# A change to a kernel

A Trainium2 kernel in raw Bass. Each change is traced through the code before it is run; then its result is given, and at the end why.

## The inputs

From the reference program:

~~~python
kernel_name = 'mk_macaron_d2_jaxref_r8_16af80'
~~~

The reference program's inputs, by name, type and shape:

~~~text
L0_attn_x: float32 [4, 1024, 128]
L0_attn_Wqkv: float32 [384, 128]
L0_attn_Wout: float32 [128, 128]
L0_attn_bout: float32 [128]
L0_ffn_router_w: float32 [8, 128]
L0_ffn_expert_bias: float32 [8]
L0_ffn_w1: float32 [8, 256, 128]
L0_ffn_w3: float32 [8, 256, 128]
L0_ffn_w2: float32 [8, 128, 256]
L0_ffn_sw1: float32 [2, 256, 128]
L0_ffn_sw3: float32 [2, 256, 128]
L0_ffn_sw2: float32 [2, 128, 256]
L1_attn_in_proj_weight: float32 [3072, 128]
L1_attn_in_proj_bias: float32 [3072]
L1_attn_out_proj_weight: float32 [128, 1024]
L1_attn_out_proj_bias: float32 [128]
L1_ffn_w_gate: float32 [352, 128]
L1_ffn_w_up: float32 [352, 128]
L1_ffn_w_down: float32 [128, 352]
~~~

## The kernel

This version passes the check below. Parts that the changes do not touch are left out, as marked.

~~~python
import concourse.bass as bass
from concourse import mybir
from contextlib import ExitStack
F32 = mybir.dt.float32
F32R = mybir.dt.float32r
ALU = mybir.AluOpType
ACT = mybir.ActivationFunctionType
AX = mybir.AxisListType
P = 128
D = 128
NT = 32
QT = 4
W = QT * P
NW = NT // QT
# ... lines 15 to 33 left out
                @block.scalar
                def _(act):
                    for sem in self.sems[2::4]:
                        act.sem_clear(sem)
                @block.sync
                def _(sp):
                    for sem in self.sems[3::4]:
                        sp.sem_clear(sem)
        return self.stack.__exit__(*e)
    def sb(self, name, shape, dt=F32):
        return self.stack.enter_context(self.nc.sbuf_tensor(f"{self.name}_{name}", shape, dt))
    def ps(self, name, shape, dt=F32):
        return self.stack.enter_context(self.nc.psum_tensor(f"{self.name}_{name}", shape, dt))
    def sem(self, name):
        self.sems.append(self.stack.enter_context(self.nc.semaphore(f"{self.name}_{name}")))
        return self.sems[-1]
def need(engine, sem, n):
    if not isinstance(n, int) or n > 0:
        engine.wait_ge(sem, n)
def peeled(engine, n, body):
    body(0)
    with engine.Fori(1, n) as k:
        body(k)
def measure(nc, C, t):
    return nc.vector.bn_stats(C["stats"][:, t * 6:t * 6 + 6], C["X"][:, t * D:(t + 1) * D])
def emit_norm_statistics(nc, C, dve, act_sem, rstd_sem, step_sem, steps, mv, std, rstd, tmp, measured=False, meanwhile=None):
    n, stats = steps, C["stats"]
    if not measured:
        for t in range(NT):
            last = measure(nc, C, t)
        last.then_inc(step_sem, 1)
        n += 1
        dve.wait_ge(step_sem, n)
    for k in range(NT):
        last = nc.vector.bn_aggr(mv[:, 2 * k:2 * k + 2], stats[:, 6 * k:6 * k + 6])
    last.then_inc(step_sem, 1)
    n += 1
    dve.wait_ge(step_sem, n)
    mvv = mv[:, :].rearrange("p (t c) -> p t c", c=2)
    nc.vector.tensor_scalar(tmp[:, 0:NT], mvv[:, :, 1], EPS, None, ALU.add).then_inc(rstd_sem, 1)
    if meanwhile:
        meanwhile()
    dve.wait_ge(act_sem, 1)
    nc.vector.reciprocal(rstd[:, :], std[:, :]).then_inc(step_sem, 1)
    n += 1
    dve.wait_ge(step_sem, n)
    nc.vector.tensor_tensor(tmp[:, NT:2 * NT], rstd[:, :], rstd[:, :], ALU.mult).then_inc(step_sem, 1)
    n += 1
    dve.wait_ge(step_sem, n)
    nc.vector.tensor_tensor(tmp[:, NT:2 * NT], tmp[:, NT:2 * NT], tmp[:, 0:NT], ALU.mult).then_inc(step_sem, 1)
    n += 1
    dve.wait_ge(step_sem, n)
    nc.vector.tensor_scalar(tmp[:, NT:2 * NT], tmp[:, NT:2 * NT], -0.5, 1.5, ALU.mult, ALU.add).then_inc(step_sem, 1)
    n += 1
    dve.wait_ge(step_sem, n)
    nc.vector.tensor_tensor(rstd[:, :], rstd[:, :], tmp[:, NT:2 * NT], ALU.mult).then_inc(step_sem, 1)
    n += 1
    dve.wait_ge(step_sem, n)
    return n
class Steps:
    def __init__(self, engine, sem, base=0):
        self.engine, self.sem, self.base, self.n = engine, sem, base, 0
    def count(self, i):
        self.n += 1
        i.then_inc(self.sem, 1)
    def last_done(self):
        self.engine.wait_ge(self.sem, self.base + self.n)
    def done(self, i):
        self.count(i)
        self.last_done()
E_ROUTED, E_SHARED, HID = 8, 2, 256
E_ALL = E_ROUTED + E_SHARED
GU = 2 * HID
HC = HID // P
BIG = 3.0e38
TOKENS = NT * P
SLOT_TILES = 2 * NT + E_ROUTED
FULL_TILES = NT - E_ROUTED + 1
LAST_FIRST_TILE = NT + E_ROUTED - 1
SLOTS = SLOT_TILES * P
# ... lines 114 to 120 stand in the diff
        self.nc, self.d = nc, C["dram"]
        self.wh, self.wl = (s.sb(n, [P, E_ALL * GU], F32R) for n in ("wh", "wl"))
        self.w2 = s.sb("w2", [P, E_ALL * HC * D])
        self.rw, self.rb = s.sb("rw", [P, 32]), s.sb("rb", [P, E_ROUTED])
def keep_busy(nc, C, bank, n):
    for _ in range(n):
        nc.tensor.matmul(bank, C["identb"][:, :], C["after_query"][:, :], start=True, stop=True, skip_group_check=True)
def moe_stage(nc, C, name, Wt, turn, fp4=None):
    X, ident, xh, xl, rank = C["X"], C["ident"], C["xh"], C["xl"], C["rank"]
    wh, wl, w2, d = Wt.wh, Wt.wl, Wt.w2, C["dram"]
    y_dram, xs_dram = C["y_dram"], C["xs_dram"][turn]
    sent1, sent2, y_sent = C["sent1"], C["sent2"], C["y_sent"]
    HALF1 = 16 * (NT // 2) * (turn + 1)
    SENT = 16 * NT * (turn + 1)
    uses = lambda u: len(range(u, QUADS, RING))
    tiles_of = lambda q: min(QT, SLOT_TILES - q * QT)
    held = lambda u: sum(tiles_of(q) for q in range(u, QUADS, RING))
    landed = lambda u, n: 16 * (turn * held(u) + min(QT * n, held(u)))
    NCHUNK = E_SHARED * HC
    ND = NW * NCHUNK
# ... lines 141 to 154 stand in the diff
        left, left_tiles, from_first, to_last = (s.sb(n, [P, 8]) for n in ("left", "left_tiles", "from_first", "to_last"))
        bounds, owner = s.sb("bounds", [1, 3 * E_ROUTED]), s.sb("owner", [1, SLOT_TILES])
        OWNERS_AT, OWN = (12, 13, 14, 16), SLOT_TILES // 4
        own = s.sb("own", [1, SLOT_TILES], mybir.dt.int32)
        dest = s.sb("dest", [P, 2, NT], mybir.dt.int32)
        ones = s.sb("ones", [P, P])
        sg = [s.sb(f"sg{u}", [P, W]) for u in range(2)]
        h = [s.sb(f"h{u}", [P, W]) for u in range(2)]
        hT = [s.sb(f"hT{u}", [P, 2, HC, P]) for u in range(2)]
        xt = sg + h
        yT = s.sb("yT", [P, W])
        score_rows = [yT[:, :], hT[0][:, :, :, :].rearrange("p u c k -> p (u c k)")]
        router_zeroed, scores_kept, scores_turned = s.sem("router_zeroed"), s.sem("scores_kept"), s.sem("scores_turned")
        xq = [s.sb(f"xq{u}", [P, QT, ROW]) for u in range(RING)]
# ... lines 169 to 174 stand in the diff
        AHEAD = 3
        row_bank = lambda w: (tp[0][:, :], tp[1][:, :], gu[0][:, 0, :], gu[0][:, 1, :])[w % (AHEAD + 1)]
        score_bank = lambda half: gu[1][:, half, :]
        turned_scores = (pm, po)
        warm_table = s.sb("warm_table", [P, 1])
        PIECES, HIGH_AT, LOW_AT = 4, (9, 10, 11, 12), (15, 17, 19, 21)
        piece = lambda i: slice(i * E_ROUTED * GU // PIECES, (i + 1) * E_ROUTED * GU // PIECES)
        sgu_loaded = s.sem("sgu_loaded")
        gu_loaded, w2_loaded, router_loaded, tables_loaded, padded = (
            s.sem(x) for x in ("gu_loaded", "w2_loaded", "router_loaded", "tables_loaded", "padded"))
        w_high, w_low = s.sem("w_high"), s.sem("w_low")
        var_ready, std_ready, step = s.sem("var_ready"), s.sem("std_ready"), s.sem("step")
        xn_ready, xt_in_psum, high_ready, low_ready, routed, copied = (
            s.sem(x) for x in ("xn_ready", "xt_in_psum", "high_ready", "low_ready", "routed", "copied"))
        rstep, gap_ready, exp_ready, gates_ready, counted, summed, owners_ready, dest_ready = (
            s.sem(x) for x in ("rstep", "gap_ready", "exp_ready", "gates_ready", "counted", "summed", "owners_ready", "dest_ready"))
        ones_set, tagged, experts_set = s.sem("ones_set"), s.sem("tagged"), s.sem("experts_set")
        gate_ready, up_ready, silu_ready, h_ready, h_used, yT_ready, y_turned, x_updated = (
            s.sem(x) for x in ("gate_ready", "up_ready", "silu_ready", "h_ready", "h_used", "yT_ready", "y_turned", "x_updated"))
        xq_loaded = [s.sem(f"xq_loaded{u}") for u in range(RING)]
        q_turned, q_high, q_low, gu_ready, q_silu, q_h, h_turned, hT_kept, yq_ready, yq_kept = (
            s.sem(x) for x in ("q_turned", "q_high", "q_low", "gu_ready", "q_silu", "q_h", "h_turned", "hT_kept", "yq_ready", "yq_kept"))
        PARTS = 4
        back = [[s.sem(f"back{k}{u}") for u in range(PARTS)] for k in range(2)]
        first_added, added = s.sem("first_added"), s.sem("added")
        LAST_FIRST = LAST_FIRST_TILE // QT
        ADD_FIRST, BACK_AT = PAIRS - NW, LAST_FIRST + RING
        YB = [XN[:, :, :].rearrange("p t c -> p (t c)")[:, 0:NT * D], raw[:, 0:NT * D]]
        wide = lambda t: t[:, :].unsqueeze(2).to_broadcast([P, NT, 8])
        results = [po, tp[1]]
        TURN_AT = (25, 27)
        turned = lambda q: (pm, tp[1], tp[0])[min(q, 2)]
        if fp4:
            NB = (2 * 3 * P + INNER) // BLK
            fw = s.sb("fw", [P, NB * BLK])
            fwb = fw[:, :].rearrange("p (n b) -> p n b", b=BLK)
            fy, fm = (raw[:, u * NB * BLK:(u + 1) * NB * BLK].rearrange("p (n b) -> p n b", b=BLK) for u in range(2))
            fam, fsc, frs = (tot[:, :, :].rearrange("p e t -> p (e t)")[:, i * NB:(i + 1) * NB] for i in range(3))
            f_loaded, f_step, f_turned = s.sem("f_loaded"), s.sem("f_step"), s.sem("f_turned")
            F_FIRST, F_STEPS = 10, 8
        g_of, up_of = (lambda i: gu[0][:, i, :]), (lambda i: gu[1][:, i, :])
        with nc.Block() as block:
            @block.sync
            def _(sp):
                nr = E_ROUTED * GU
                sp.wait_ge(router_zeroed, 1)
                sp.dma_start(Wt.rw[:, 0:E_ROUTED], d["router_w"]).then_inc(router_loaded, 16)
                sp.dma_start(Wt.rb[:, :], d["router_b"].to_broadcast([P, E_ROUTED])).then_inc(router_loaded, 16)
                sp.dma_start(raw[:, nr:], d["sgu"]).then_inc(sgu_loaded, 16)
                sp.dma_start(raw[:, 0:nr], d["gu"]).then_inc(gu_loaded, 16)
                for dst, src in ((before[:, :], "c_before"), (slot_ids[:, :], "c_slot_ids"),
                                 (ids[:, :, :].rearrange("p k t -> p (k t)"), "c_ids"), (restart[:, :], "c_restart")):
                    sp.dma_start(dst, d[src]).then_inc(tables_loaded, 16)
                sp.dma_start(w2[:, E_ROUTED * HC * D:], d["sw2"]).then_inc(w2_loaded, 16)
                sp.dma_start(w2[:, 0:E_ROUTED * HC * D], d["w2"]).then_inc(w2_loaded, 16)
                sp.dma_start(xs_dram, d["c_pad"]).then_inc(padded, 16)
                def load_back(k, parts=range(PARTS)):
                    for part in parts:
                        c = slice(part * NT * D // PARTS, (part + 1) * NT * D // PARTS)
                        sp.dma_start(YB[k][:, c], y_dram[k * TOKENS:(k + 1) * TOKENS, :].rearrange("(p t) c -> p (t c)", p=P)[:, c]).then_inc(back[k][part], 16)
                if fp4:
                    sp.wait_ge(w_low, 1 + PIECES)
                    sp.wait_ge(f_step, 1)
                    for i, n in enumerate(("w_gate", "w_up")):
                        for c, (a, k) in enumerate(IC):
                            o = (3 * i + c) * P
                            sp.dma_start(fw[0:k, o:o + P], d[n][a:a + k, :]).then_inc(f_loaded, 16)
                    sp.dma_start(fw[:, 6 * P:], d["w_down"]).then_inc(f_loaded, 16)
                for half in range(2):
                    sp.wait_ge(sent1[half], HALF1)
                for q in range(QUADS):
                    if q == FULL_TILES // QT:
# ... lines 247 to 258 stand in the diff
                    sp.wait_ge(f_step, 1 + F_STEPS)
                load_back(1)
            @block.gpsimd
            def _(pool):
                g_ = nc.gpsimd
                I32 = mybir.dt.int32
# ... lines 265 to 270 stand in the diff
                g_.tensor_scalar(to_last[:, :], rank[:, :], 1.0 * P, -1.0 * P, ALU.mult, ALU.add).then_inc(experts_set, 1)
                pool.wait_ge(tables_loaded, 64)
                g_.tensor_copy(XN[:, :, D:D + 1].bitcast(I32), ids[:, 0, :].unsqueeze(2)).then_inc(tagged, 1)
                g_.memset(XN[:, :, D + 1:D + 2], 1.0).then_inc(tagged, 1)
                pool.wait_ge(tagged, 2)
                pool.wait_ge(xn_ready, NT)
                pool.wait_ge(padded, 16)
                pool.wait_ge(dest_ready, 1)
                for half in range(2):
                    send(0, half, sent1[half])
                pool.wait_ge(gates_ready, 2)
                pool.wait_ge(dest_ready, 2)
                for half in range(2):
                    t = slice(half * NT // 2, (half + 1) * NT // 2)
                    pool.wait_ge(sent1[half], HALF1)
                    g_.tensor_copy(XN[:, t, D:D + 1].bitcast(I32), ids[:, 1, t].unsqueeze(2)).then_inc(tagged, 1)
                    g_.tensor_copy(XN[:, t, D + 1:D + 2], g2[:, t].unsqueeze(2)).then_inc(tagged, 1)
                    pool.wait_ge(tagged, 4 + 2 * half)
                    send(1, half, sent2)
                for j in range(SLOT_TILES):
                    q = j // QT
                    pool.wait_ge(yq_kept, j + 1)
                    pool.wait_ge(xq_loaded[q % RING], 16 * (q // RING + 1))
                    g_.indirect_dma_start(y_dram, bass.IndirectOffsetOnAxis(xq[q % RING][:, j % QT, D:D + 1].bitcast(I32), 0),
                                          yq[q % RING][:, j % QT, :], None).then_inc(y_sent[q % RING], 16)
            @block.tensor
            def _(pe):
                mm = nc.tensor.matmul
                def turn_rows(q):
                    pe.wait_ge(xq_loaded[q % RING], 16 * (q // RING + 1))
                    if q == 0:
                        pe.wait_ge(dest_ready, 2)
                    if q == 2:
                        pe.wait_ge(x_updated, NW)
                    if q > 2:
                        pe.wait_ge(q_low, q)
                    for j in range(tiles_of(q)):
                        last = nc.tensor.transpose(turned(q)[:, j * P:(j + 1) * P], xq[q % RING][:, j, 0:D], ident[:, :])
                    last.then_inc(q_turned, 1)
                def gate_up(r, es):
                    q = r // 2
                    pe.wait_ge(q_low, q + 1)
                    if r == 0:
                        pe.wait_ge(silu_ready, ND)
                        pe.wait_ge(w_low, 1 + PIECES)
                    if r == 1:
                        pe.wait_ge(h_ready, ND)
                    need(pe, q_h, r - 1)
                    for u in range(2):
                        c = slice((2 * (r % 2) + u) * P, (2 * (r % 2) + u + 1) * P)
                        for xv, wt, a, b in ((xqh, wh, True, False), (xql, wh, False, False), (xqh, wl, False, True)):
                            last = mm(gu[r % 2][:, u, :], xv[q % 2][:, c], wt[:, bass.ds(es[u] * GU, GU)], start=a, stop=b)
                    last.then_inc(gu_ready, 1)
                def turn_hidden(r):
                    pe.wait_ge(q_h, r + 1)
                    need(pe, hT_kept, r)
                    for u in range(2):
                        for c in range(HC):
                            o = (u * HC + c) * P
                            last = nc.tensor.transpose(pm[:, o:o + P], h[r % 2][:, o:o + P], ident[:, :])
                    last.then_inc(h_turned, 1)
                def down(r, es):
                    pe.wait_ge(hT_kept, r + 1)
                    if r == 0:
                        pe.wait_ge(yT_ready, NW)
                    need(pe, yq_kept, 2 * (r - 1))
                    for u in range(2):
                        o = u * P
                        for c in range(HC):
                            last = mm(results[r % 2][:, o:o + P], hT[r % 2][:, u, c, :], w2[:, bass.ds(es[u] * (HC * D) + c * D, D)], start=(c == 0), stop=(c == HC - 1), skip_group_check=True)
                    last.then_inc(yq_ready, 1)
                def experts(r):
                    return [pe.value_load(own[0:1, 2 * r + u:2 * r + u + 1], min_val=0, max_val=E_ROUTED - 1) for u in range(2)]
                def shared_gate_up(n):
                    w, i = n // NCHUNK, n % NCHUNK
                    e, c = E_ROUTED + i // HC, i % HC
                    o = e * GU + c * P
                    xw = slice(w * W, (w + 1) * W)
                    need(pe, silu_ready, n - 1)
                    for wt, xv, a, b in ((wh, xh, True, False), (wh, xl, False, False), (wl, xh, False, True)):
# ... lines 351 to 356 left out
                def shared_down(n):
# ... lines 358 to 361 left out
                    o = (E_ROUTED * HC + i) * D
# ... lines 363 to 396 left out
                for n in range(ND):
# ... lines 398 to 402 left out
                    if n in (0, COUNT2):
# ... lines 404 to 407 left out
                        cv = (one1, one2)[k][:, :, :].rearrange("p t e -> p (t e)")
                        mm(pm[:, 0:NT * 8], ones[:, :], cv, start=True, stop=True, skip_group_check=True)
                        mm(pm[:, NT * 8:2 * NT * 8], before[:, :], cv, start=True, stop=True, skip_group_check=True).then_inc(summed, 1)
# ... lines 411 to 441 left out
            def _(act):
# ... lines 443 to 446 left out
                for w in range(NW):
# ... lines 448 to 455 left out
                    if w == 3:
                        act.wait_ge(sgu_loaded, 16)
                        c = slice(E_ROUTED * GU, E_ALL * GU)
# ... lines 459 to 469 left out
                def keep(j):
# ... lines 471 to 473 left out
                    if j % QT == 0:
                        need(act, y_sent[q % RING], landed(q % RING, q // RING))
                    a.activation(yq[q % RING][:, j % QT, :], results[r % 2][:, (j % 2) * P:(j % 2 + 1) * P], ACT.Copy,
                                 scale=xq[q % RING][:, j % QT, D + 1:D + 2]).then_inc(yq_kept, 1)
# ... lines 478 to 509 left out
            def _(dve):
# ... lines 511 to 520 left out
                def rest(w):
# ... lines 522 to 537 left out
                for w in range(NW):
                    rest(w)
                    if w + AHEAD < NW:
                        normalise(w + AHEAD)
                    if w == 5:
                        low_weights(slice(E_ROUTED * GU, E_ALL * GU), 1)
# ... lines 544 to 555 left out
                def largest(src, m, one, k):
                    st.done(v.tensor_reduce(m[:, :], src[:, :, :], AX.X, ALU.max))
                    st.done(v.tensor_tensor(eq[:, :, :], src[:, :, :], wide(m), ALU.is_equal))
                    st.done(v.tensor_tensor(eq[:, :, :], eq[:, :, :], rankv, ALU.mult))
                    st.done(v.tensor_reduce(r1[:, :], eq[:, :, :], AX.X, ALU.max))
                    v.tensor_tensor(one[:, :, :], eq[:, :, :], wide(r1), ALU.is_equal).then_inc(counted, 1)
                    dve.wait_ge(counted, k + 1)
                def order(k, hidden_at):
                    dve.wait_ge(summed, k + 1)
                    st.done(v.tensor_copy(tot[:, :, :], pm[:, 0:NT * 8].rearrange("p (t e) -> p e t", e=8)))
                    st.done(v.tensor_tensor_scan(incl[:, :], restart[:, :], tot[:, :, :].rearrange("p e t -> p (e t)"), 0.0, ALU.mult, ALU.add))
                    iv = incl[:, :].rearrange("p (e t) -> p e t", e=8)
                    st.count(v.tensor_tensor(pos[:, :, :], iv, tot[:, :, :], ALU.subtract))
# ... lines 569 to 585 left out
                    st.done(v.tensor_tensor(pos[:, :, :], pos[:, :, :], pm[:, NT * 8:2 * NT * 8].rearrange("p (t e) -> p e t", e=8), ALU.add))
                    st.done(v.tensor_tensor(tot[:, :, :], pos[:, :, :], each(limit), ALU.is_ge))
                    st.count(v.tensor_tensor(pos[:, :, :], pos[:, :, :], each(base), ALU.add))
                    st.done(v.tensor_tensor(tot[:, :, :], tot[:, :, :], each(step_up), ALU.mult))
                    st.done(v.tensor_tensor(pos[:, :, :], pos[:, :, :], tot[:, :, :], ALU.add))
                def position(one, p, k):
                    st.done(v.tensor_tensor(one[:, :, :], one[:, :, :], pos[:, :, :].rearrange("p e t -> p t e"), ALU.mult))
                    st.done(v.tensor_reduce(p[:, :], one[:, :, :], AX.X, ALU.add))
                    v.tensor_scalar(dest[:, k, :], p[:, :], 0.0, None, ALU.add).then_inc(dest_ready, 1)
                def make_room():
                    iv = incl[:, :].rearrange("p (e t) -> p e t", e=8)
# ... lines 597 to 600 left out
                def make_bounds():
                    e = lambda i: bounds[0:1, i * E_ROUTED:(i + 1) * E_ROUTED]
                    st.count(v.tensor_copy(e(0), cum[0][0:1, :]))
                    st.count(v.tensor_scalar(e(1), from_first[0:1, :], cum[0][0:1, 7:8], float(P), ALU.add, ALU.add))
                    st.done(v.tensor_scalar(e(2), cum[1][0:1, :], cum[0][0:1, 7:8], float(P * E_ROUTED), ALU.add, ALU.add))
                def owners(part):
                    c = slice(part * OWN, (part + 1) * OWN)
                    below = yq[part][0:1, :, :].rearrange("p j c -> p (j c)")[:, 0:OWN * 3 * E_ROUTED].rearrange("p (j e) -> p j e", e=3 * E_ROUTED)
                    st.done(v.tensor_tensor(below, bounds[:, :].unsqueeze(1).to_broadcast([1, OWN, 3 * E_ROUTED]),
                                            slot_ids[:, c].unsqueeze(2).to_broadcast([1, OWN, 3 * E_ROUTED]), ALU.is_le))
                    st.done(v.tensor_reduce(owner[:, c], below, AX.X, ALU.add))
                    if part == 3:
                        st.done(v.tensor_copy(own[:, :], owner[:, :]))
                        v.tensor_scalar(own[:, :], own[:, :], E_ROUTED - 1, None, ALU.bitwise_and).then_inc(owners_ready, 1)
                for half in range(2):
                    dve.wait_ge(scores_turned, half + 1)
                    st.done(v.tensor_tensor(L[:, half * NT // 2:(half + 1) * NT // 2, :].rearrange("p (g j) e -> p g j e", g=QT),
                                            turned_scores[half][:, :].rearrange("p (j g e) -> p g j e", j=QT, g=QT)[:, :, :, 0:E_ROUTED],
                                            Wt.rb[:, :].unsqueeze(1).unsqueeze(1).to_broadcast([P, QT, QT, E_ROUTED]), ALU.add))
                largest(L, m1, one1, 0)
                shared_hidden(0)
                st.done(v.tensor_scalar(L2[:, :, :], one1[:, :, :], -BIG, None, ALU.mult))
                st.done(v.tensor_tensor(L2[:, :, :], L2[:, :, :], L[:, :, :], ALU.add))
# ... lines 624 to 626 left out
                position(one1, p1, 0)
                make_room()
                shared_hidden(4)
                largest(L2, m2, one2, 1)
# ... lines 631 to 636 left out
                position(one2, p2, 1)
# ... lines 638 to 735 left out
NU = CH1 * NW
# ... lines 737 to 740 left out
def tail_stage(nc, C, name, Wt, out):
    X, ident, mask16, stats, d = C["X"], C["ident"], C["mask16"], C["stats"], C["dram"]
    wguT, wdT = Wt.wguT, Wt.wdT
    AHEAD = 12
# ... lines 745 to 762 left out
    L_S, L_TURN, L_PV, L_OUT = 1, 11, 12, 14
    spare = lambda T: T < AHEAD - 1 or T >= AHEAD + NU + L_PV
    HIGH_AT, LOW_AT = {1: 0, 3: 1, 4: 2}, {4: (0, 1), 5: (2, 3), 6: (4, 5), 7: (6, 7), 8: (8,), 9: (9,)}
    U = mybir.dt.uint32
    with Scope(nc, name) as s:
# ... lines 768 to 800 left out
        def gate_bank(n, j, c):
            return p4 if c and spare(2 * n + 2 + j) else gup
        def turn_bank(n, j):
            return p5 if j and spare(2 * n + 7) else tf
        with nc.Block() as block:
# ... lines 806 to 1219 left out
            def _(pool):
                g_ = nc.gpsimd
                st = Steps(pool, nroot)
                def inverse_root(k):
# ... lines 1224 to 1226 left out
                    st.count(g_.tensor_scalar(var[:, t], var[:, t], -0.5, None, ALU.mult))
                    st.done(g_.tensor_scalar(root[:, t], root[:, t], ROOT_SCALE, None, ALU.mult))
                    for turn in range(3):
                        st.done(g_.tensor_tensor(sq[:, t], root[:, t], root[:, t], ALU.mult))
                        st.done(g_.tensor_tensor(sq[:, t], sq[:, t], var[:, t], ALU.mult))
                        st.done(g_.tensor_scalar(sq[:, t], sq[:, t], 1.5, None, ALU.add))
                        op = g_.tensor_tensor((rstd if turn == 2 else root)[:, t], sq[:, t], root[:, t], ALU.mult)
                        if turn < 2 or centred:
                            st.done(op)
                    if centred:
                        st.done(g_.tensor_tensor(sq[:, t], means[:, t, 0], rstd[:, t], ALU.mult))
                        op = g_.tensor_scalar(shift[:, t], sq[:, t], -1.0, None, ALU.mult)
                    op.then_inc(scaled, 1)
                def negate(n):
                    u, c = n % 2, slice(0 if n - 2 in PAIR else HB, HB + XB if n in PAIR else HB)
                    pool.wait_ge(qstep, QSTEPS * (quantised(n) - 1) + 2)
                    g_.tensor_scalar(neg[u][:, c], sc[u][:, c], -1.0, None, ALU.mult).then_inc(neg_ready, 1)
                def scale_back(n):
# ... lines 1245 to 1247 left out
                    if n in PAIR:
                        need(pool, x_turned, NTH[n])
                        g_.tensor_tensor(q[:, HB:, :], y[u][:, HB:, :], over_block(neg[u][:, HB:]), ALU.mult).then_inc(xq_ready, 1)
                    if n - 2 in PAIR:
                        need(pool, h_turned, 2 * NTH[n - 2])
                        g_.tensor_tensor(q[:, 0:HB, :], y[u][:, 0:HB, :], over_block(neg[u][:, 0:HB]), ALU.mult).then_inc(hq_ready, 1)
                def low_weights(r):
# ... lines 1255 to 1259 left out
                    g_.tensor_tensor(piece(wl), piece(raw), piece(wh).bitcast(F32), ALU.subtract).then_inc(wl_ready, 1)
                def add_bias(w):
# ... lines 1262 to 1264 left out
                    g_.tensor_tensor(xs, xs, bo[:, :].unsqueeze(1).to_broadcast([P, QT, D]), ALU.add).then_inc(biased, 1)
                def expand(j):
# ... lines 1267 to 1270 left out
                    g_.tensor_tensor(pm[j % 2][:, :, :, :], Pn[:, h0:h0 + 8, :].unsqueeze(3).to_broadcast([P, 8, SEQ1, PER]),
                                     mask16[:, :].unsqueeze(1).unsqueeze(1).to_broadcast([P, 8, SEQ1, PER]), ALU.mult).then_inc(expanded, 1)
                for T in TICKS:
                    n, i, even = T // 2, T - AHEAD, T % 2 == 0
                    some = n in PAIR or n - 2 in PAIR
                    if T == 2:
                        pool.wait_ge(small_loaded, 64)
                        g_.tensor_copy(bvw[:, :, :], bv[:, :].unsqueeze(2).to_broadcast([P, CH1, P])).then_inc(spread, 1)
# ... lines 1279 to 1300 left out
def attention0_stage(nc, C, name, Wt):
# ... lines 1302 to 1305 left out
    with Scope(nc, name) as s:
# ... lines 1307 to 1310 left out
        RING = 3
        Q = [s.sb(f"Q{u}", [P, SEQ0], F32R) for u in range(2)]
        QK = [s.sb(f"QK{u}", [P, SEQ0], F32R) for u in range(RING)]
# ... lines 1314 to 1356 left out
        USES, MAXIMUM, EXPONENTIAL = [], 0, 1
# ... lines 1358 to 1376 left out
        with nc.Block() as block:
            @block.sync
            def _(sp):
                sp.dma_start(raw, d["qkv_w"]).then_inc(loaded, 16)
                sp.dma_start(bo, d["bout"].to_broadcast([P, D])).then_inc(bo_loaded, 16)
                def spread_keys(G, c, done):
                    for h in range(4):
                        r = slice(32 * h, 32 * h + 32)
                        sp.dma_start(KM[G % 2][r, h % 2, c].bitcast(F32), QK[G % RING][r, c].bitcast(F32)).then_inc(done, 16)
# ... lines 1386 to 1423 left out
            def _(pe):
# ... lines 1425 to 1446 left out
                def buffer_free(kind, G, n):
# ... lines 1448 to 1453 left out
                    if u >= 3:
                        before, g, k = USES[u - 3]
                        need(pe, *((maxed, NM * g + k + 1) if before == MAXIMUM else (exp_done, NE * g + k + 1)))
# ... lines 1457 to 1484 left out
                def exp_unit(G, e):
# ... lines 1486 to 1490 left out
                    for pair in range(2):
                        r = slice(64 * pair, 64 * pair + 64)
                        last = mm(b[:, 2 * pair:2 * pair + 2, 0:width * P], QK[G % RING][r, kt * P:(kt + 1) * P],
# ... lines 1494 to 1684 left out
            def _(dve):
                v = nc.vector
                def split(G, i, k):
                    need(dve, high_done, 4 * G + k + 1)
                    dst = Q[G % 2] if i // 2 else QK[G % RING]
                    if i // 2:
                        need(dve, st_ready, NE * (G - 2) + (NE0 if i % 2 else 0) + 1 if G >= 2 else 0)
                    else:
                        need(dve, st_ready, NE * (G - RING + 1))
# ... lines 1694 to 1787 left out
            def _(pool):
                g_ = nc.gpsimd
                def select(G, j, c):
                    need(pool, exp_done, NE * G + FIRST_OF[j] + 1)
                    blk = Pr[j % 4][:, :, c * P:(c + 1) * P]
                    g_.affine_select(blk, blk, [[0, 4], [1, P]], ALU.is_ge, 0.0, base=0, channel_multiplier=-1).then_inc(selected, 1)
                g_.memset(KM[0][:, 0, :].bitcast(F32), 0.0).then_inc(zeroed, 1)
                pool.wait_ge(xn_ready, NT)
                g_.memset(parts[:, :, :, :], -BIG).then_inc(ready, 1)
                g_.memset(V[:, :, :, DH0:DH0 + 1], 1.0).then_inc(ones_set, 1)
                g_.memset(mw[:, :, :, :].bitcast(F32), 0.0).then_inc(ready, 1)
                for buf in (QM[0], KM[1], QM[1]):
                    g_.memset(buf[:, :, :].bitcast(F32), 0.0).then_inc(zeroed, 1)
# ... lines 1801 to 1803 left out
                g_.tensor_tensor(xt, xt, bo.unsqueeze(1).to_broadcast([P, NT, D]), ALU.add).then_inc(biased, 1)
# ... lines 1805 to 1809 left out
def build(nc, d, out):
    with Scope(nc, "k") as s:
        BF16 = mybir.dt.bfloat16
        X = s.sb("X", [P, NT * D])
        C = dict(X=X, stats=s.sb("stats", [P, NT * 6]), ident=s.sb("ident", [P, P]), rank=s.sb("rank", [P, E_ROUTED]),
# ... lines 1815 to 1819 left out
        C["y_sent"] = [s.sem(f"y_sent{u}") for u in range(RING)]
# ... lines 1821 to 1857 left out
def kernel(**inputs):
# ... lines 1859 to 1874 left out
    after = np.where(p[None] > p[:, None], NEG, 0.0).astype(np.float32)
# ... lines 1876 to 1880 left out
    arrays = {
# ... lines 1882 to 1891 left out
        "c_rank": c(np.broadcast_to(np.arange(E_ROUTED, 0, -1, dtype=np.float32), (P, E_ROUTED))),
        "c_after_query": after, "c_rows": c(rows), "c_headmask": c((p[:, None] // 32 == np.arange(4)[None]).astype(np.float32)), "c_mask16": mask16,
        "c_before": (p[:, None] < p[None]).astype(np.float32), "c_slot_ids": (P * np.arange(SLOT_TILES, dtype=np.float32)).reshape(1, -1),
        "c_ids": c((p[:, None, None] * NT + t[None, None] + TOKENS * np.arange(2)[None, :, None]).reshape(P, -1).astype(np.float32)),
        "c_restart": c(np.broadcast_to((np.arange(E_ROUTED * NT) % NT > 0).astype(np.float32), (P, E_ROUTED * NT))), "c_pad": pad,
# ... lines 1897 to 1904 left out
~~~

## The check

Each version is built for the chip and then run in the instruction-level simulator with its race detector on. The run must end, and the outputs must be finite and agree with the reference within bounds. A version can fail by a data race, a semaphore race, a deadlock, NaN or inf, wrong values, a read of memory that it has not written, or a refusal by the build. The simulator fills memory that was never written with NaN and refuses most reads of bytes that still belong to an earlier tile.

## Change 1, to the kernel above

~~~diff
--- before.py
+++ after.py
@@ -114,7 +114,7 @@
 ROW = D + 2
 QUADS = -(-SLOT_TILES // QT)
 PAIRS = SLOT_TILES // 2
-RING = 6
+RING = 8
 ROUND = 2.0 ** 23
 class MoeWeights:
     def __init__(self, nc, C, s):
@@ -141,14 +141,13 @@
     COUNT2, GATES_AT = 6, 6
     with Scope(nc, name) as s:
         XN = s.sb("XN", [P, NT, ROW])
-        before, slot_ids = s.sb("before", [P, P]), s.sb("slot_ids", [1, SLOT_TILES])
-        ids, restart = s.sb("ids", [P, 2, NT]), s.sb("restart", [P, E_ROUTED * NT])
+        rest, rested = s.sb("rest", [P, NT]), s.sem("rested")
+        slot_ids = s.sb("slot_ids", [1, SLOT_TILES])
+        ids = s.sb("ids", [P, 2, NT])
         raw = s.sb("raw", [P, E_ALL * GU])
         mv = s.sb("mv", [P, NT * 2])
         std, rstd, tmp = s.sb("std", [P, NT]), s.sb("rstd", [P, NT]), s.sb("tmp", [P, 2 * NT])
-        L, eq, L2 = s.sb("L", [P, NT, 8]), s.sb("eq", [P, NT, 8]), s.sb("L2", [P, NT, 8])
-        one1, one2 = s.sb("one1", [P, NT, 8]), s.sb("one2", [P, NT, 8])
-        tot, incl, pos = s.sb("tot", [P, 8, NT]), s.sb("incl", [P, 8 * NT]), s.sb("pos", [P, 8, NT])
+        tot = s.sb("tot", [P, 8, NT])
         m1, m2, r1, dif, ex, den, g1, g2, p1, p2 = (s.sb(n, [P, NT]) for n in ("m1", "m2", "r1", "dif", "ex", "den", "g1", "g2", "p1", "p2"))
         tiles, base, limit, step_up = (s.sb(n, [P, 8]) for n in ("tiles", "base", "limit", "step_up"))
         cum = [s.sb(f"cum{u}", [P, 8]) for u in range(2)]
@@ -169,6 +168,10 @@
         xqh = [s.sb(f"xqh{u}", [P, W], F32R) for u in range(2)]
         xql = [s.sb(f"xql{u}", [P, W], F32R) for u in range(2)]
         yq = [s.sb(f"yq{u}", [P, QT, D]) for u in range(RING)]
+        spare = lambda i: yq[i // 2][:, 2 * (i % 2):2 * (i % 2) + 2, :].rearrange("p j c -> p (j c)")
+        by_tile, by_expert = (lambda i: spare(i).rearrange("p (t e) -> p t e", e=8)), (lambda i: spare(i).rearrange("p (e t) -> p e t", e=8))
+        L, eq, L2, one1, one2 = (by_tile(i) for i in range(8, 13))
+        incl, pos, restart, before = spare(13), by_expert(14), spare(7), spare(15)[:, 0:P]
         gu = [s.ps(f"gu{u}", [P, 2, 512]) for u in range(2)]
         tp = [s.ps(f"tp{u}", [P, 512]) for u in range(2)]
         pm, po = s.ps("pm", [P, 512]), s.ps("po", [P, 512])
@@ -247,12 +250,13 @@
                         sp.wait_ge(sent2, SENT)
                     if q >= RING:
                         sp.wait_ge(y_sent[q % RING], landed(q % RING, q // RING))
-                    if q in (BACK_AT, BACK_AT + 1):
+                    if q == BACK_AT:
                         if q == BACK_AT:
                             sp.wait_ge(y_sent[LAST_FIRST % RING], landed(LAST_FIRST % RING, LAST_FIRST // RING + 1))
-                        load_back(0, range(2 * (q - BACK_AT), 2 * (q - BACK_AT) + 2))
+                        load_back(0, (0, 1))
                     rows_of = xs_dram[q * W:q * W + tiles_of(q) * P, :]
                     sp.dma_start(xq[q % RING][:, 0:tiles_of(q), :], rows_of.rearrange("(j p) c -> p j c", p=P)).then_inc(xq_loaded[q % RING], 16)
+                load_back(0, (2, 3))
                 for u in range(RING):
                     sp.wait_ge(y_sent[u], landed(u, uses(u)))
                 if fp4:
@@ -265,6 +269,8 @@
                 def send(k, half, sent):
                     for t in range(half * NT // 2, (half + 1) * NT // 2):
                         g_.indirect_dma_start(xs_dram, bass.IndirectOffsetOnAxis(dest[:, k, t:t + 1], 0), XN[:, t, :], None).then_inc(sent, 16)
+                        g_.tensor_copy(rest[:, :], ids[:, 0, :]).then_inc(rested, 1)
+                        pool.wait_ge(rested, k * NT + t + 1)
                 g_.memset(Wt.rw[:, :], 0.0).then_inc(router_zeroed, 1)
                 g_.memset(ones[:, :], 1.0).then_inc(ones_set, 1)
                 g_.tensor_scalar(from_first[:, :], rank[:, :], -1.0 * P, 1.0 * P * E_ROUTED, ALU.mult, ALU.add).then_inc(experts_set, 1)
~~~

### Trace

1. Hunks in order.
 - `RING = 6` becomes 8: lengths of `xq`, `yq`, `xq_loaded`, `y_sent`; `uses`, `held`, `landed`, `BACK_AT`.
 - `rest` [P,32] and semaphore `rested` are added; separate buffers `before`, `restart`, `L`, `eq`, `L2`, `one1`, `one2`, `incl`, `pos` go.
 - Those nine names become views of `yq[3]` to `yq[7]`.
 - `load_back(0, ...)`: parts 0, 1 at `BACK_AT`, parts 2, 3 after the quad loop.
 - `send`: each scatter is followed by a GpSimd copy of `ids` into `rest`, and a wait.

2. Constants. `SLOT_TILES` = 2*32+8 = 72, `QUADS` = 18, `PAIRS` = 36, `LAST_FIRST_TILE` = 39, `LAST_FIRST` = 9. `BACK_AT` goes from 15 to 17. Quad 18 does not exist, so the old `q in (BACK_AT, BACK_AT + 1)` would have lost parts 2 and 3; the moved call issues them. `attention0_stage` sets its own `RING = 3`. `C["y_sent"]` is made with `range(RING)`, so it has eight entries.

3. Space, per partition. Added: two `xq` slots 2*4*130*4 = 4160, two `yq` slots 2*4*128*4 = 4096, `rest` 128, in all 8384 bytes. Removed: `before` 512, `restart` 1024, five [32,8] buffers 5120, `incl` and `pos` 2048, in all 8704. The stage shrinks by 320 bytes. Semaphores grow by two `y_sent`, two `xq_loaded` and one `rested`; the named ones in the stage remain far below the 256 that the Trainium skill's overview gives.

4. View geometry. `spare(i)` is half of `yq[i // 2]`, 256 columns. Indices 8 to 12 give `L`=`yq[4]` low, `eq`=`yq[4]` high, `L2`, `one1` in `yq[5]`, `one2`=`yq[6]` low; 13 `incl`=`yq[6]` high; 14 `pos`=`yq[7]` low; 15 `before`=`yq[7]` columns 256 to 383; 7 `restart`=`yq[3]` high. No two of these overlap. Each slice is contiguous, so `"p j c -> p (j c)"` merges, and splitting 256 as (32, 8) or (8, 32) is exact. `pos[...]rearrange("p e t -> p t e")` and the merged `cv` keep unit or regular steps. `before` is an fp32 [128,128] stationary operand in SBUF; DMA, VectorE and TensorE may all use these bytes.

5. Does `owners` destroy `restart`? It writes `yq[part][0:1]` columns 0 to 18*24-1 = 431 for parts 0 to 3. Part 3 overlaps `restart` columns 256 to 431 on partition 0. The readers of `restart` are the scans in `order(0)` and `order(1)`. `owners` reads `bounds`, which `make_bounds` fills from `cum[1]`, a second-choice quantity. The call sites of `owners` are left out, but a valid owner calculation needs the second order finished. Both run on VectorE, and the scan ends with `st.done`, so the overlap is write-after-finished-read. Parts 0 to 2 touch `yq[0..2]` only, which hold no view.

6. Can ScalarE's `keep` overwrite a view too early? With q below 8, `need(act, y_sent[...], landed(u, 0))` is 0 on turn 0, so it gives no protection. The chain must come from elsewhere. `keep` writes from `results`, which PE makes in `down`; PE's first `turn_rows(0)` has `pe.wait_ge(dest_ready, 2)`. The second `dest_ready` increment is the last line of `position(one2, p2, 1)`. Before it on VectorE come `largest`, `order`, `make_room`, each closed by `st.done` or `counted`; a later `st.done` also covers an earlier `st.count`, since the wait is on the cumulative total. PE reads of `one1`, `one2`, `before` finished before `summed`, on which `order` waits. So the uses shown of all views in `yq[4..7]` are over before any routed pair starts. The gate lines after that are left out; the names visible for them (`dif`, `ex`, `den`) are still separate buffers.

7. First writes. `restart` and `before` come from the four table DMAs on `tables_loaded`, as earlier. `L` is written in both halves before `largest(L, ...)`; `eq`, `L2`, `one1`, `one2` are written whole before reads; `incl` by the scan; `pos` by the subtract. No view is read before it is written. On turn 1 a table DMA into `yq[3]` follows the stage of turn 0, in which sync waits `y_sent[u] >= landed(u, uses(u))` for every u, so scatters out of its `yq` have landed.

8. Ring trips. Loads 0 to 7 need no `y_sent` on the slot; q = 6 (25 // 4) still waits `sent2`, so quads 6 to 17, which may hold second choices, load after all of them. q = 8 waits `landed(0, 1)` = 64 on turn 0: four scatters from quad 0. q = 16 waits `landed(0, 2)` = 128, q = 17 `landed(1, 2)` = 128. `held(0)` = `held(1)` = 12, others 8, total 72. Could a later quad's scatters fill the count? Quad 8's scatter needs `xq_loaded[0] >= 32`, issued only after the wait for quad 0, so each wait has one meaning. Turn 1 starts from 16*held(u), all landed.

9. `load_back(0)` reads rows written by quads 0 to 9. By q = 17 sync has waited slots 0 to 7 for quads 0 to 7, then quad 8 at q = 16 and quad 9 at q = 17. All those are complete. It overwrites XN, whose last DMA readers are covered by `sent2` at q = 6. Parts 2 and 3 after the loop need no additional data.

10. Could the later load deadlock? VectorE's use of part 0 appears tied to `ADD_FIRST` = 28, in code left out. Sync reaches `load_back(0, (0, 1))` after quad 9, that is pairs 18 and 19, and parts 2 and 3 follow the quad 17 load with no intervening wait. Pair 28 is later, so no cycle shows.

11. `send` and `rested`. With k = 0, t = 0 the target is 1; t = 31 gives 32; k = 1, t = 0 gives 33, t = 31 gives 64. Each copy increments once, and both halves are sent per k, so each wait equals the copies issued. The waits also order successive writes of `rest`. `ids` is fully loaded through `pool.wait_ge(tables_loaded, 64)`. Shapes are [P,32] to [P,32], both SBUF fp32, legal on GpSimd. The name `rest` inside `_(dve)` is a local function; `send` sees the tensor.

12. Weighing. Riskiest new access: `keep` writing `yq[4..7]` over the routing views with no slot wait; it closes by `pe.wait_ge(dest_ready, 2)`. The second is `owners(3)` over `restart`, closed by VectorE's program order and `st.done`. Some residual doubt lies in left-out uses of the views and of `back`. Nothing printed leads to a fault, so the forecast is a pass.

Verdict before the run: it passes the check (chance of passing: 82 in 100).

### Result

The version passed the check.

## Why change 1 passed

A near version deadlocked:

~~~text
DeadlockException: Deadlock detected!
simulate(): machine quiescent with 11 timeline(s) still parked — deadlock:
  Core 0: DVE is stuck at I-5421 (TensorScalarPtr, kernel.py:701): m1_back02 (Sem176) is 0 and must be >= 16. Nothing found on this core adds to it under that name.
  Core 0: SP is stuck at I-199 (EventSemaphore, just after kernel.py:258): k_y_sent0 (Sem103) is 160 and must be >= 192. PL I-884 (DMACopy, kernel.py:299) would add 16, but comes 2 instructions after I-881, where PL is stuck; 13 more instructions would add to it.
[cut]
~~~

From that version to this one:

~~~diff
--- before.py
+++ after.py
@@ -251,10 +251,11 @@
                     if q >= RING:
                         sp.wait_ge(y_sent[q % RING], landed(q % RING, q // RING))
-                    if q in (BACK_AT, BACK_AT + 1):
+                    if q == BACK_AT:
                         if q == BACK_AT:
                             sp.wait_ge(y_sent[LAST_FIRST % RING], landed(LAST_FIRST % RING, LAST_FIRST // RING + 1))
-                        load_back(0, range(2 * (q - BACK_AT), 2 * (q - BACK_AT) + 2))
+                        load_back(0, (0, 1))
                     rows_of = xs_dram[q * W:q * W + tiles_of(q) * P, :]
                     sp.dma_start(xq[q % RING][:, 0:tiles_of(q), :], rows_of.rearrange("(j p) c -> p j c", p=P)).then_inc(xq_loaded[q % RING], 16)
+                load_back(0, (2, 3))
                 for u in range(RING):
                     sp.wait_ge(y_sent[u], landed(u, uses(u)))
~~~

The place most easily broken is the reload of `y_dram` for the first choices. With `RING = 8` and `LAST_FIRST` = 39 // 4 = 9, `BACK_AT` is 17. `QUADS` is 18, so the quad loop ends at q = 17, and a load tied to q = 18 never runs.

The near version kept `if q in (BACK_AT, BACK_AT + 1)`, so only parts 0 and 1 were issued. Its message fits exactly: DVE waits for `m1_back02` to reach 16, and nothing found on the core adds to it. SP had already left the quad loop and waited for `k_y_sent0` >= 192 = 16*12. The value 160 is ten scatters: eight from quads 0 and 8, and two of quad 16's four. The Pool loop therefore likely waits at j = 66 for `yq_kept`, starved by the parked DVE; the links between them are left out.

`load_back(0, (2, 3))` after the loop issues the missing parts before the final `y_sent` waits. The rows are ready: q = 16 waits for quad 8, and q = 17 waits `landed(1, 2)` = 128 for quad 9. XN is free since `sp.wait_ge(sent2, SENT)` at q = 6.

The rule comes from the code and the message: each `back` wait needs a load that is really issued.

The trace in hindsight. The forecast was right. Step 2 decided it: it found that quad 18 does not exist and that the moved call supplies parts 2 and 3; steps 9 and 10 closed the data and the cycle. Step 12 ranked `keep` over the routing views first, while the near version's run points at the reload.

Step 3 asserts "far below the 256" without a count, and the message already numbers one semaphore Sem176. Steps 5, 6 and 10 lean on left-out call sites, gate lines and VectorE waits. The pass settles these doubts for the simulator: the build found room, and no race or cycle arose. It settles nothing about the chip.

To carry over. When a ring length changes, recompute every loop index derived from it and check that each index still occurs, so that every load some engine waits for is issued before the issuing queue reaches a wait that depends on it.
